# A change to a kernel

A Trainium2 kernel in raw Bass. Each change is traced through the code before it is run; then its result is given, and at the end why.

## The inputs

The reference program's inputs, by name, type and shape:

~~~text
L0_attn_x: float32 [8, 1024, 512]
L0_attn_W1: float32 [512, 3072]
L0_attn_b1: float32 [3072]
L0_attn_W2: float32 [1024, 512]
L0_attn_b2: float32 [512]
L0_attn_init_h: float32 [1024]
L0_ffn_gate_w: float32 [512, 32]
L0_ffn_shared_gate_w: float32 [512, 1024]
L0_ffn_shared_up_w: float32 [512, 1024]
L0_ffn_shared_down_w: float32 [1024, 512]
L0_ffn_routed_gate_w: float32 [32, 512, 1024]
L0_ffn_routed_up_w: float32 [32, 512, 1024]
L0_ffn_routed_down_w: float32 [32, 1024, 512]
~~~

## The kernel

This version passes the check below. Parts that the changes do not touch are left out, as marked.

~~~python
from contextlib import ExitStack
import concourse.bass as bass
from concourse import mybir
ALU = mybir.AluOpType
ACT = mybir.ActivationFunctionType
F32 = mybir.dt.float32
F32R = mybir.dt.float32r
BF16 = mybir.dt.bfloat16
I32 = mybir.dt.int32
U32 = mybir.dt.uint32
AX_X = mybir.AxisListType.X
P = 128
CHUNK = 512
TILES = CHUNK // P
EPS = 1e-5
class Shapes:
    def __init__(self, x, W1, gate_w, sgw):
        self.B, self.S, self.D = x.shape
        self.T = self.B * self.S
        self.KD = self.D // P
        self.DIN = W1.shape[1] // 3
        self.NB = self.DIN // P
        self.E = gate_w.shape[1]
        self.I = sgw.shape[1]
        self.NI = self.I // P
        self.NCH = self.T // CHUNK
        self.NT = self.T // P
        self.NS = self.NT + self.E
class Kit:
    def __init__(self, nc, ctx):
        self.nc, self.ctx, self.sems = nc, ctx, []
        ctx.callback(self.clear)
    def clear(self):
        if self.sems:
            self.nc.clear_and_free_semaphores(self.sems)
            self.nc.all_engine_barrier()
    def sb(self, name, shape, dt=F32):
        return self.ctx.enter_context(self.nc.sbuf_tensor(name, shape, dt))
    def ps(self, name, shape, dt=F32):
        return self.ctx.enter_context(self.nc.psum_tensor(name, shape, dt))
    def sem(self, name):
        self.sems.append(self.nc.alloc_semaphore(name))
        return self.sems[-1]
def settle(eng, settled):
    eng.sem_inc(settled, 1)
def matmul_pairs(pe, out, w, x, start, stop):
    pe.matmul(out, w[0], x[0], start=start, stop=False)
    pe.matmul(out, w[0], x[1], start=False, stop=False)
    return pe.matmul(out, w[1], x[0], start=False, stop=stop)
def round_hi(act, hi, raw, done):
    act.activation(hi, raw, ACT.Copy).then_inc(done, 1)
def leave_lo(eng, lo, raw, hi, done):
    eng.tensor_tensor(lo, raw, hi, ALU.subtract).then_inc(done, 1)
def at_least(eng, sem, value):
    if not isinstance(value, int) or value > 0:
        eng.wait_ge(sem, value)
def shared_sweep(nc, z, x, gate_w, sgw, suw, sdw, xT, xT_dram, xs_dram, ss_dram, onehot, ident, tok_dram,
                 slot, token, first_tile, b1, b1s, init_h, i0):
    NT, NS, T = z.NT, z.NS, z.T
    N = NT * z.E
    KD, NI, E, D, I, NCH = z.KD, z.NI, z.E, z.D, z.I, z.NCH
# ... lines 62 to 64 left out
    with ExitStack() as ctx:
# ... lines 66 to 69 left out
        QC = I // TILES
# ... lines 71 to 74 left out
        def part(key, hi_lo, src):
            stage = raw[len(order) % 2][:, 0:src.shape[1] * src.shape[2]]
            parts[key] = (hi_lo, src, stage.rearrange("p (a b) -> p a b", a=src.shape[1]))
            order.append(key)
        def down_part(n):
            ks = slice(n * NI // TILES, (n + 1) * NI // TILES)
            part(("down", n), [w[:, ks, :] for w in dnp], sdw.rearrange("(k p) d -> p k d", p=P)[:, ks, :])
# ... lines 82 to 106 left out
        TB = CHUNK // E
# ... lines 108 to 114 left out
        before = k.sb("before", [P, P], BF16)
# ... lines 116 to 134 left out
        def turned(c, q):
            if isinstance(c, int) and c == 0 and q > 0:
                return (psG[0], psG[1], psU[0])[q - 1][:].rearrange("p (k t) -> p k t", k=KD)
            return psT[:]
# ... lines 139 to 161 left out
        const_done = k.sem("const_done")
        settled = k.sem("settled1")
        rs_done = k.sem("rs_done")
        sort_const = k.sem("sort_const")
# ... lines 166 to 182 left out
        def chunks(eng, one):
            for j in range(2):
                one(j, j, 0, True, NCH > 2)
            if NCH > 4:
                with eng.Fori(1, NCH // 2 - 1) as it:
                    for j in range(2):
                        one(it * 2 + j, j, it, True, True)
            it = NCH // 2 - 1
            for j in range(2):
                one(it * 2 + j, j, it, j == 0, False)
        def nxt(c, j, it):
            return c + 1, 1 - j, it + j
        def nxt2(c, j, it):
            return c + 2, j, it + 1
        def weights(c, b, split):
            if isinstance(c, int) and c == 0:
                if b % 2 == 0 and b + 2 < NI:
                    split((0, b // 2 + 1))
                    split((1, b // 2 + 1))
                elif b % 2 == 1:
                    split(("down", b // 2))
        @block.sync
        def _(sp):
            def load(c, j, it):
                at_least(sp, xs_stored, (c - 1) * 16)
                sp.dma_start(x_in[:, j], x_v[c]).then_inc(x_loaded[j], 16)
            def store_xT(c, j, it):
                sp.wait_ge(xlo_done, (c + 1) * TILES)
                sp.dma_start(xT_dram[c], xT[j][:].bitcast(F32)).then_inc(xT_stored[j], 16)
            def store_xs(c, j, it):
                sp.wait_ge(xs_done, (c + 1) * TILES)
                sp.dma_start(xs_v[c], x_in[:, j]).then_inc(xs_stored, 16)
            def one(c, j, it, more, more2):
                if more2 and not (isinstance(c, int) and c == 0):
                    load(*nxt2(c, j, it))
                if more:
                    store_xT(*nxt(c, j, it))
                for q in range(TILES):
                    if q == TILES // 2 and more:
                        store_xs(*nxt(c, j, it))
                    sp.wait_ge(y_copied, c * TILES + q + 1)
                    sp.dma_start(ss_t[c * TILES + q][:, 0:D], y[:, q % 2]).then_inc(y_stored[q % 2], 16)
            load(0, 0, 0)
            for n, key in enumerate(order):
                at_least(sp, w_lo, n - 1)
                sp.dma_start(parts[key][2], parts[key][1]).then_inc(w_loaded[key], 16)
                if n == 1:
                    load(1, 1, 0)
                elif key == (1, TILES - 1):
                    store_xT(0, 0, 0)
                    store_xs(0, 0, 0)
                    if NCH > 2:
                        load(2, 0, 1)
            sp.wait_ge(sort_const, 4)
            sp.dma_start(tok_dram.rearrange("(s p) a -> s (p a)", p=P), fill[:]).then_inc(filled, 16)
            sp.dma_start(b1s[:], b1.rearrange("(g p) -> p g", p=P),
                         allow_slow_non_contiguous=True).then_inc(small, 16)
            sp.dma_start(i0[:], init_h.rearrange("(g p) -> p g", p=P),
                         allow_slow_non_contiguous=True).then_inc(small, 16)
            chunks(sp, one)
            sp.wait_ge(filled, 16)
            sp.wait_ge(small, 32)
            sp.wait_ge(xs_stored, 16 * NCH)
            for j in range(2):
                sp.wait_ge(xT_stored[j], 16 * (NCH // 2))
                sp.wait_ge(y_stored[j], 16 * (NCH * TILES // 2))
        @block.gpsimd
        def _(pool):
            pool.iota(iota_e[:], [[1, E]], base=0, channel_multiplier=0,
                      allow_small_or_imprecise_dtypes=True).then_inc(const_done, 1)
            pool.memset(eps[:], EPS).then_inc(const_done, 1)
            pool.memset(ident[:], 0.0).then_inc(const_done, 1)
            pool.wait_ge(const_done, 3)
            pool.affine_select(out=ident[:], in_=ident[:], compare_op=ALU.not_equal, fill=1.0, base=0,
                               pattern=[[-1, P]], channel_multiplier=1).then_inc(const_done, 1)
            def prep(c, j, it):
                pool.wait_ge(r0_done, c + 1)
                settle(pool, settled)
                pool.tensor_scalar(vr[:], mv[:, j, :, 1], EPS, None, ALU.add).then_inc(newton, 1)
                pool.wait_ge(newton, c * 5 + 1)
                pool.tensor_tensor(vrr[:], vr[:], r0[:], ALU.mult).then_inc(newton, 1)
                pool.wait_ge(newton, c * 5 + 2)
                pool.tensor_tensor(half[:], vrr[:], r0[:], ALU.mult).then_inc(newton, 1)
                pool.wait_ge(newton, c * 5 + 3)
                settle(pool, settled)
                pool.tensor_scalar(vr[:], half[:], -0.5, 1.5, ALU.mult, ALU.add).then_inc(newton, 1)
                pool.wait_ge(newton, c * 5 + 4)
                at_least(pool, xn_done, (c - 1) * TILES)
                at_least(pool, rs_done, c - 1)
                pool.tensor_tensor(rstd[:, j], vr[:], r0[:], ALU.mult).then_inc(newton, 1)
            def scale(c, j, it):
                pool.wait_ge(score_done, c + 1)
                pool.wait_ge(newton, c * 5 + 5)
                at_least(pool, xs_done, c * TILES)
                pool.tensor_tensor(rs[:], rstd[:, j], score[:], ALU.mult).then_inc(rs_done, 1)
                pool.wait_ge(rs_done, c + 1)
                pool.wait_ge(xn_done, (c + 1) * TILES)
                settle(pool, settled)
                for q in range(TILES):
                    pool.tensor_scalar(x_in[:, j, q], x_in[:, j, q], mv[:, j, q, 0:1], rs[:, q:q + 1],
                                       ALU.subtract, ALU.mult).then_inc(xs_done, 1)
            def one(c, j, it, more, more2):
                if more2:
                    prep(*nxt2(c, j, it))
                if more:
                    scale(*nxt(c, j, it))
            prep(0, 0, 0)
            pool.memset(before[:], 1.0).then_inc(sort_const, 1)
            pool.memset(ones[:], 1.0).then_inc(sort_const, 1)
            pool.memset(fill[:], T).then_inc(sort_const, 1)
            pool.iota(token[:], [[P, NT]], base=0, channel_multiplier=1).then_inc(sort_const, 1)
            pool.wait_ge(sort_const, 4)
            pool.affine_select(out=before[:], in_=before[:], compare_op=ALU.is_gt, fill=0.0, base=0,
                               pattern=[[1, P]], channel_multiplier=-1).then_inc(sort_const, 1)
            prep(1, 1, 0)
            scale(0, 0, 0)
            chunks(pool, one)
        @block.scalar
        def _(act):
            act.wait_ge(const_done, 4)
            def hi(key):
                act.wait_ge(w_loaded[key], 16)
                round_hi(act, parts[key][0][0], parts[key][2], w_hi)
            def roots(c, j, it):
                act.wait_ge(mv_done, (c + 1) * TILES)
                at_least(act, r0_done, c)
                act.activation(std[:], mv[:, j, :, 1], ACT.Sqrt, bias=eps[:, 0:1]).then_inc(std_done, 1)
            def x_hi(c, j, it, q):
                act.wait_ge(xpose_done, c * TILES + q + 1)
                if q == 0:
                    at_least(act, xT_stored[j], it * 16)
                    at_least(act, u_mm, (c - 1) * NI)
                act.activation(xT[j][:, 0, :, q * P:(q + 1) * P], turned(c, q), ACT.Copy).then_inc(xhi_done, 1)
            def scores(c, j, it):
                act.wait_ge(top_done, (c + 1) * TILES)
                at_least(act, rs_done, c)
                act.activation(score[:], top[:, :, 0], ACT.Sigmoid).then_inc(score_done, 1)
            def h_hi(c, b):
                act.wait_ge(h_done, c * NI + b + 1)
                if b == 0:
                    at_least(act, y_mm, c * TILES)
                act.activation(hT[:, 0, b], h[:, b % 2], ACT.Copy).then_inc(hhi_done, 1)
            def one(c, j, it, more, more2):
                for b in range(NI):
                    act.wait_ge(g_mm, c * NI + b + 1)
                    at_least(act, hhi_done, c * NI + b - 1)
                    at_least(act, hlo_done, c * NI + b - 1)
                    act.activation(h[:, b % 2], psG[b % 2][:], ACT.Silu).then_inc(sg_done, 1)
                    if b >= 1:
                        h_hi(c, b - 1)
                    if more and b % 2 == 0:
                        x_hi(*nxt(c, j, it), b // 2)
                    weights(c, b, hi)
                h_hi(c, NI - 1)
                if more2:
                    roots(*nxt2(c, j, it))
                for q in range(TILES):
                    act.wait_ge(y_mm, c * TILES + q + 1)
                    at_least(act, y_stored[q % 2], (c * (TILES // 2) + q // 2) * 16)
                    act.activation(y[:, q % 2], psY[q % 2][:], ACT.Copy).then_inc(y_copied, 1)
                    if more and q == 0:
                        scores(*nxt(c, j, it))
            roots(0, 0, 0)
            hi("router")
            for q in range(TILES):
                x_hi(0, 0, 0, q)
            hi((0, 0))
            hi((1, 0))
            roots(1, 1, 0)
            scores(0, 0, 0)
            chunks(act, one)
        @block.vector
        def _(dve):
            dve.wait_ge(const_done, 4)
            def lo(key):
                dve.wait_ge(w_hi, order.index(key) + 1)
                (hi_part, lo_part), _, raw_part = parts[key]
                leave_lo(dve, lo_part, raw_part, hi_part, w_lo)
            def stats_of(c, j, it, q):
                if q == 0:
                    dve.wait_ge(x_loaded[j], (it + 1) * 16)
                    at_least(dve, mv_done, c * TILES)
                dve.bn_stats(stats[:, q], x_in[:, j, q]).then_inc(stats_done, 1)
            def moments(c, j, it):
                dve.wait_ge(stats_done, (c + 1) * TILES)
                at_least(dve, xs_done, (c - 1) * TILES)
                at_least(dve, xn_done, (c - 1) * TILES)
                settle(dve, settled)
                for q in range(TILES):
                    dve.bn_aggr(mv[:, j, q], stats[:, q]).then_inc(mv_done, 1)
            def normalise(c, j, it):
                dve.wait_ge(std_done, c + 1)
                at_least(dve, newton, c * 5)
                dve.reciprocal(r0[:], std[:]).then_inc(r0_done, 1)
                dve.wait_ge(newton, c * 5 + 5)
                at_least(dve, xpose_done, c * TILES)
                for q in range(TILES):
                    dve.tensor_scalar(xn[:, q], x_in[:, j, q], mv[:, j, q, 0:1], rstd[:, j, q:q + 1],
                                      ALU.subtract, ALU.mult).then_inc(xn_done, 1)
            def x_lo(c, j, it, q):
                dve.wait_ge(xhi_done, c * TILES + q + 1)
                sl = slice(q * P, (q + 1) * P)
                dve.tensor_tensor(xT[j][:, 1, :, sl], turned(c, q), xT[j][:, 0, :, sl], ALU.subtract)\
                    .then_inc(xlo_done, 1)
            def experts_out(c, j, it):
                dve.wait_ge(logits_mm, c + 1)
                at_least(dve, hhi_done, c * NI - 1)
                at_least(dve, hlo_done, c * NI - 1)
                dve.tensor_copy(by_expert, psL[:]).then_inc(by_expert_done, 1)
            def route(c, j, it):
# ... lines 393 to 397 left out
                at_least(dve, score_done, c)
                settle(dve, settled)
                for q in range(TILES):
                    dve.max(top[:, q], logits[:, q]).then_inc(top_done, 1)
                dve.wait_ge(top_done, (c + 1) * TILES)
                at_least(dve, topf_done, c)
                settle(dve, settled)
                for q in range(TILES):
                    dve.max_index(topi[:, q], top[:, q], logits[:, q]).then_inc(topi_done, 1)
# ... lines 407 to 413 left out
            def h_mul(c, b):
                dve.wait_ge(sg_done, c * NI + b + 1)
                dve.wait_ge(u_mm, c * NI + b + 1)
                dve.tensor_tensor(h[:, b % 2], h[:, b % 2], psU[b % 2][:], ALU.mult).then_inc(h_done, 1)
            def h_lo(c, b):
                dve.wait_ge(hhi_done, c * NI + b + 1)
                dve.tensor_tensor(hT[:, 1, b], h[:, b % 2], hT[:, 0, b], ALU.subtract).then_inc(hlo_done, 1)
            steps = [0]
            def link(ins):
                steps[0] += 1
                ins.then_inc(sort_step, 1)
                dve.wait_ge(sort_step, steps[0])
            def counts(n):
                t0, t1 = pieces[n]
                dve.wait_ge(piece_mm, n + 1)
                dve.tensor_copy(tot[:, :, t0:t1], psY[n % 2][:, 0:(t1 - t0) * E].rearrange("p (t e) -> p e t", e=E))\
                    .then_inc(piece_read, 1)
# ... lines 431 to 464 left out
            def slots():
                link(dve.tensor_tensor(cand, cand, onehot[:], ALU.mult))
                link(dve.tensor_reduce(slot_f[:], cand, AX_X, ALU.add))
                link(dve.tensor_copy(slot[:], slot_f[:]))
# ... lines 469 to 491 left out
            def start(c):
                for q in range(TILES):
                    stats_of(c, c, 0, q)
                moments(c, c, 0)
# ... lines 496 to 508 left out
        def _(pe):
            pe.wait_ge(const_done, 4)
            def transposes(c, j, it, q):
                pe.wait_ge(xn_done, c * TILES + q + 1)
                if not (isinstance(c, int) and c == 0):
                    pe.wait_ge(xlo_done, c * TILES + q)
                    if q == 0:
                        pe.wait_ge(logits_done, c)
                for kb in range(KD):
                    mm = pe.transpose(turned(c, q)[:, kb, :], xn[:, q, kb * P:(kb + 1) * P], ident[:])
                mm.then_inc(xpose_done, 1)
            def router(c, j, it):
                pe.wait_ge(xlo_done, (c + 1) * TILES)
                at_least(pe, by_expert_done, c)
                for kb in range(KD):
                    for a in range(2):
                        mm = pe.matmul(psL[:], rt[:, kb].rearrange("p h e -> p (h e)"), xT[j][:, a, kb, :],
                                       start=(kb == 0 and a == 0), stop=(kb == KD - 1 and a == 1))
                mm.then_inc(logits_mm, 1)
            def turn_logits(c, j, it):
                pe.wait_ge(by_expert_done, c + 1)
                settle(pe, settled)
                for q in range(TILES):
                    mm = pe.transpose(by_token[:, q, :], by_expert[:, q * P:(q + 1) * P], ident[0:2 * E, 0:2 * E])
                mm.then_inc(by_token_done, 1)
# ... lines 534 to 585 left out
def recurrence_sweep(nc, z, xT, xT_dram, W1, b1s, W2, b2, i0, ss_dram, slot, token, tok_dram, first_tile,
                     starts):
    KD, NB, D, B, NCH = z.KD, z.NB, z.D, z.B, z.NCH
    CPS = z.S // CHUNK
    assert CPS == 2 and B >= 2
    UPS = CPS * NB
    ss_t = ss_dram.rearrange("(t p) d -> t p d", p=P)
    GI, GF, GH = 2, 1, 0
    SIGMOID_SET, TINY = "sigmoid_and_others", 1e-30
    with ExitStack() as ctx:
# ... lines 596 to 600 left out
        def w1_part(w, kb):
            return w.rearrange("p k (g n) -> p k g n", g=3)[:, :, :, kb * P:(kb + 1) * P]
# ... lines 603 to 644 left out
        table_written = k.sem("table_written")
        settled = k.sem("settled2")
        w1_loaded = [k.sem(f"w1_loaded{j}") for j in range(2)]
        w2_loaded = [k.sem(f"w2_loaded{j}") for j in range(2)]
        w1_hi, w1_lo, w2_hi, w2_lo = (k.sem(n) for n in ("w1_hi", "w1_lo", "w2_hi", "w2_lo"))
        def bias(g, kb):
            return b1s[:, g * NB + kb:g * NB + kb + 1]
        def bank(n, g):
            return gate[(3 * n + g) % 4]
        def sequences(eng, body):
            body(0, 0, True)
            with eng.Fori(1, B) as seq:
                body(seq * UPS, seq, False)
        block = ctx.enter_context(nc.Block())
        @block.sync
        def _(sp):
            def load_weights(kb):
                j = kb % 2
                at_least(sp, w2_lo, kb - 1)
                for kk in range(KD):
                    sp.dma_start(raw1[j][:, kk], w1_part(w1v, kb)[:, kk]).then_inc(w1_loaded[j], 16)
                sp.dma_start(raw2[j], w2v[:, kb, :]).then_inc(w2_loaded[j], 16)
            def load(c, j):
                sp.wait_ge(h_mm, (c - 1) * NB)
                sp.dma_start(xT[j][:].bitcast(F32), xT_dram[c - CPS]).then_inc(xT_loaded[j], 16)
            def store(c, place):
                for q in range(TILES):
                    sp.wait_ge(y_done, c * TILES + q + 1)
                    sp.dma_start(ss_t[place * TILES + q][:, D:2 * D], y[:, q]).then_inc(y_stored[q], 16)
            load_weights(0)
            sp.dma_start(b2row[:], b2.rearrange("(a n) -> a n", a=1)).then_inc(small, 16)
            for kb in range(1, NB):
                load_weights(kb)
            store(0, (B - 1) * CPS)
            load(2, 0)
            store(1, (B - 1) * CPS + 1)
            if B > 2:
                with sp.Fori(1, B - 1) as seq:
                    c0 = seq * CPS
                    load(c0 + 1, 1)
                    store(c0, c0 - CPS)
                    load(c0 + 2, 0)
                    store(c0 + 1, c0 + 1 - CPS)
            c0 = (B - 1) * CPS
            load(c0 + 1, 1)
            store(c0, c0 - CPS)
            store(c0 + 1, c0 + 1 - CPS)
            sp.wait_ge(table_written, 16 * z.NT)
            for q in range(TILES):
                sp.wait_ge(y_stored[q], 16 * NCH)
        @block.gpsimd
        def _(pool):
            pool.memset(one_row[:], 1.0).then_inc(rows_set, 1)
            pool.memset(tiny[:], TINY).then_inc(rows_set, 1)
            def tail(U, kb):
                pool.wait_ge(scan_done, U + 1)
                settle(pool, settled)
                pool.tensor_copy(state[:, kb:kb + 1], hs[:, CHUNK - 1:CHUNK]).then_inc(state_done, 1)
            def body(u0, seq, first):
                for n in range(UPS):
                    U, kb = u0 + n, n % NB
                    if first:
                        for t in range(n * z.NT // UPS, (n + 1) * z.NT // UPS):
                            pool.indirect_dma_start(
                                out=tok_dram, out_offset=bass.IndirectOffsetOnAxis(ap=slot[:, t:t + 1], axis=0),
                                in_=token[:, t:t + 1], in_offset=None).then_inc(table_written, 16)
                    tail(U, kb)
            sequences(pool, body)
        @block.scalar
        def _(act):
            act.preload_act_table_set(SIGMOID_SET)
            act.activation(i1[:], i0[:], ACT.Sigmoid).then_inc(init_done, 1)
            act.wait_ge(rows_set, 2)
            def split(U):
                act.wait_ge(scan_done, U + 1)
                act.wait_ge(out_mm, U)
                act.activation(hT[:, 0, :], hs[:], ACT.Copy).then_inc(hi_done, 1)
            def hi(kb):
                j, n = kb % 2, kb // 2 + 1
                act.wait_ge(w1_loaded[j], n * 16 * KD)
                round_hi(act, w1_part(w1[0][:], kb), raw1[j], w1_hi)
                act.wait_ge(w2_loaded[j], n * 16)
                round_hi(act, w2[0][:, kb, :], raw2[j], w2_hi)
            hi(0)
            hi(1)
            def body(u0, seq, first):
                act.preload_act_table_set(SIGMOID_SET)
                for n in range(UPS):
                    U, kb = u0 + n, n % NB
                    act.wait_ge(f_mm, U + 1)
                    act.wait_ge(df_done, U)
                    act.activation(lf[:], bank(n, 0)[:], ACT.Sigmoid, bias=bias(GF, kb)).then_inc(sf_done, 1)
                    if not (first and n == 0):
                        split(U - 1)
                    act.wait_ge(i_mm, U + 1)
                    act.activation(li[:], bank(n, 1)[:], ACT.Sigmoid, bias=bias(GI, kb)).then_inc(si_done, 1)
                    act.wait_ge(sf_done, U + 1)
                    act.activation(lf[:], lf[:], ACT.Ln, bias=tiny[:, 0:1]).then_inc(lnf_done, 1)
                    act.wait_ge(si_done, U + 1)
                    act.activation(li[:], li[:], ACT.Ln, bias=tiny[:, 0:1]).then_inc(lni_done, 1)
                    act.wait_ge(h_mm, U + 1)
                    act.wait_ge(bg_done, U)
                    act.activation(gh[:], bank(n, 2)[:], ACT.Sigmoid, bias=bias(GH, kb)).then_inc(sh_done, 1)
                    act.wait_ge(df_done, U + 1)
                    act.wait_ge(scan_done, U)
                    act.activation(qb[:], df[:], ACT.Sigmoid).then_inc(b_done, 1)
                    act.activation(pa[:], df[:], ACT.Sigmoid, scale=-1.0).then_inc(a_done, 1)
                    if first and n + 2 < NB:
                        hi(n + 2)
            sequences(act, body)
            split(B * UPS - 1)
        @block.vector
        def _(dve):
            dve.tensor_scalar(bh5[:], b1s[:, GH * NB:(GH + 1) * NB], 0.5, None, ALU.add).then_inc(consts, 1)
            dve.wait_ge(init_done, 1)
            dve.scalar_tensor_tensor(start[:], i0[:], 0.5, i1[:], ALU.add, ALU.max).then_inc(consts, 1)
            def scan(U, n):
                kb = n % NB
                dve.wait_ge(b_done, U + 1)
                dve.wait_ge(g_done, U + 1)
                dve.tensor_tensor(qb[:], qb[:], gh[:], ALU.mult).then_inc(bg_done, 1)
                dve.wait_ge(bg_done, U + 1)
                dve.wait_ge(a_done, U + 1)
                dve.wait_ge(state_done, U)
                dve.wait_ge(hi_done, U)
                dve.wait_ge(lo_done, U)
                first = start if n < NB else state
                dve.tensor_tensor_scan(hs[:], pa[:], qb[:], first[:, kb:kb + 1], ALU.mult, ALU.add)\
                    .then_inc(scan_done, 1)
            def split(U):
                dve.wait_ge(hi_done, U + 1)
                dve.tensor_tensor(hT[:, 1, :], hs[:], hT[:, 0, :], ALU.subtract).then_inc(lo_done, 1)
            def output(c):
                for q in range(TILES):
                    if q < TILES - 1:
                        dve.wait_ge(y_mm, c * (TILES - 1) + q + 1)
                    else:
                        dve.wait_ge(out_mm, (c + 1) * NB)
                    dve.wait_ge(y_stored[q], c * 16)
                    dve.tensor_tensor(y[:, q], psY[q][:], b2all[:], ALU.add).then_inc(y_done, 1)
            def lo(kb):
                j = kb % 2
                dve.wait_ge(w1_hi, kb + 1)
                leave_lo(dve, w1_part(w1[1][:], kb), raw1[j], w1_part(w1[0][:], kb), w1_lo)
                dve.wait_ge(w2_hi, kb + 1)
                leave_lo(dve, w2[1][:, kb, :], raw2[j], w2[0][:, kb, :], w2_lo)
            lo(0)
            dve.wait_ge(b2_mm, 1)
            dve.tensor_copy(b2all[:], psY[0][:]).then_inc(consts, 1)
            dve.wait_ge(consts, 3)
            lo(1)
            dve.tensor_copy(starts[:], first_tile[0:1, :]).then_inc(starts_done, 1)
            def body(u0, seq, first):
                for n in range(UPS):
                    U, kb = u0 + n, n % NB
                    lag = not (first and n == 0)
                    if lag:
                        scan(U - 1, (n - 1) % UPS)
                        split(U - 1)
                    dve.wait_ge(lnf_done, U + 1)
                    dve.scalar_tensor_tensor(lf[:], bank(n, 0)[:], bias(GF, kb), lf[:], ALU.add, ALU.min)\
                        .then_inc(logf_done, 1)
                    dve.wait_ge(lni_done, U + 1)
                    dve.scalar_tensor_tensor(li[:], bank(n, 1)[:], bias(GI, kb), li[:], ALU.add, ALU.min)\
                        .then_inc(logi_done, 1)
                    dve.wait_ge(logf_done, U + 1)
                    dve.wait_ge(logi_done, U + 1)
                    dve.wait_ge(a_done, U)
                    dve.wait_ge(b_done, U)
                    dve.tensor_tensor(df[:], li[:], lf[:], ALU.subtract).then_inc(df_done, 1)
                    dve.wait_ge(sh_done, U + 1)
                    dve.scalar_tensor_tensor(gh[:], bank(n, 2)[:], bh5[:, kb:kb + 1], gh[:], ALU.add, ALU.max)\
                        .then_inc(g_done, 1)
                    if first and n + 2 < NB:
                        lo(n + 2)
                    if kb == 0 and lag:
                        output(seq * CPS + n // NB - 1)
            sequences(dve, body)
            scan(B * UPS - 1, UPS - 1)
            split(B * UPS - 1)
            output(NCH - 1)
            dve.wait_ge(starts_done, 1)
        @block.tensor
        def _(pe):
            pe.wait_ge(small, 16)
            pe.wait_ge(rows_set, 1)
            pe.matmul(psY[0][:], one_row[:], b2row[:], start=True, stop=True).then_inc(b2_mm, 1)
            pe.wait_ge(consts, 3)
            def outputs(U, n, c):
                kb = n % NB
                pe.wait_ge(hi_done, U + 1)
                if isinstance(U, int) and U < NB:
                    pe.wait_ge(w2_lo, U + 1)
                if kb == 0:
                    pe.wait_ge(y_done, c * TILES)
                for q in range(TILES):
                    for w in w2:
                        pe.matmul(psY[q][:], hT[:, 0, q * P:(q + 1) * P], w[:, kb, :],
                                  start=kb == 0 and w is w2[0], stop=False)
                pe.wait_ge(lo_done, U + 1)
                for q in range(TILES):
                    mm = pe.matmul(psY[q][:], hT[:, 1, q * P:(q + 1) * P], w2[0][:, kb, :],
                                   start=False, stop=kb == NB - 1)
                    if kb == NB - 1 and q < TILES - 1:
                        mm.then_inc(y_mm, 1)
                mm.then_inc(out_mm, 1)
            def gate_mm(n, g, third, j, done):
                kb = n % NB
                cols = slice(third * z.DIN + kb * P, third * z.DIN + (kb + 1) * P)
                for kk in range(KD):
                    mm = matmul_pairs(pe, bank(n, g)[:], (w1[0][:, kk, cols], w1[1][:, kk, cols]),
                                      (xT[j][:, 0, kk, :], xT[j][:, 1, kk, :]), kk == 0, kk == KD - 1)
                mm.then_inc(done, 1)
            def body(u0, seq, first):
                for n in range(UPS):
                    U, kb, j = u0 + n, n % NB, n // NB
                    if kb == 0:
                        at_least(pe, xT_loaded[j], seq * 16)
                    if first and n < NB:
                        pe.wait_ge(w1_lo, n + 1)
                    if not (first and n < 2):
                        pe.wait_ge(g_done, U - 1)
                    gate_mm(n, 0, GF, j, f_mm)
                    pe.wait_ge(logf_done, U)
                    gate_mm(n, 1, GI, j, i_mm)
                    pe.wait_ge(logi_done, U)
                    gate_mm(n, 2, GH, j, h_mm)
                    if not (first and n == 0):
                        outputs(U - 1, (n - 1) % UPS, seq * CPS + (n - 1) // NB)
            sequences(pe, body)
            outputs(B * UPS - 1, UPS - 1, NCH - 1)
def routed_sweep(nc, z, x, rgw, ruw, rdw, xs_dram, ss_dram, tok_dram, starts, ident, out):
    KD, NI, D, E, NS, NT, T = z.KD, z.NI, z.D, z.E, z.NS, z.NT, z.T
    HALF = z.I // 2
    KH = NI // 2
    PARTS = 6
    G0, U0, G1, U1, D0, D1 = range(PARTS)
    x_rows = x.rearrange("b s d -> (b s) d")
    out_rows = out.rearrange("b s d -> (b s) d")
    with ExitStack() as ctx:
        k = Kit(nc, ctx)
        raw = [k.sb(f"raw{q}", [P, 4, 512]) for q in range(PARTS)]
        whi = [k.sb(f"whi{q}", [P, 4, 512], F32R) for q in range(PARTS)]
        wlo = [k.sb(f"wlo{q}", [P, 4, 512], F32R) for q in range(PARTS)]
        xg = k.sb("xg", [P, D])
        xT = k.sb("txT", [P, 2, KD, P], F32R)
        sg = [k.sb(f"tsg{n}", [P, HALF]) for n in range(2)]
        h = [k.sb(f"th{n}", [P, HALF]) for n in range(2)]
        hT = [k.sb(f"thT{n}", [P, 2, KH, P], F32R) for n in range(2)]
        ss = k.sb("shared_and_s", [P, 2 * D])
        xr = k.sb("xr", [P, D])
        zb = k.sb("zb", [P, D])
        yo = k.sb("yo", [P, D])
        back_i = k.sb("back_i", [NS, P], I32)
        back = k.sb("back", [NS, P])
        clipped = k.sb("clipped", [P, NS])
        gather_at = k.sb("gather_at", [P, NS + NT + 2], I32)
        scatter_at = k.sb("scatter_at", [P, NS + NT + 2], I32)
        at_next = k.sb("at_next", [P, 1], I32)
        at_this = k.sb("at_this", [P, 1], I32)
        at_out = k.sb("at_out", [P, 1], I32)
        psG = [k.ps(f"tG{n}", [P, HALF]) for n in range(2)]
        psU = [k.ps(f"tU{n}", [P, HALF]) for n in range(2)]
        psX = k.ps("tX", [P, KD, P])
        psH = [k.ps(f"tH{n}", [P, KH, P]) for n in range(2)]
        psY = k.ps("tY", [P, D])
        raw_loaded = [k.sem(f"raw_loaded{q}") for q in range(PARTS)]
        whi_done = [k.sem(f"whi_done{q}") for q in range(PARTS)]
        wlo_done = [k.sem(f"wlo_done{q}") for q in range(PARTS)]
        settled = k.sem("settled")
        returned = k.sem("returned")
        back_done = k.sem("back_done")
        turned_table = k.sem("turned_table")
        table = k.sem("table")
        xg_loaded = k.sem("xg_loaded")
        xr_loaded = k.sem("xr_loaded")
        ss_loaded = k.sem("ss_loaded")
        out_stored = k.sem("out_stored")
        turned_x = k.sem("turned_x")
        xhi = k.sem("txhi")
        xlo = k.sem("txlo")
        at_next_done = k.sem("at_next_done")
        at_this_done = k.sem("at_this_done")
        at_out_done = k.sem("at_out_done")
        zs_done = k.sem("zs_done")
        yo_done = k.sem("yo_done")
        hhi = [k.sem(f"thhi{n}") for n in range(2)]
        used = [k.sem(f"used{q}") for q in range(PARTS)]
        sg_done = [k.sem(f"tsg_done{n}") for n in range(2)]
        h_done = [k.sem(f"th_done{n}") for n in range(2)]
        turned_h = [k.sem(f"turned_h{n}") for n in range(2)]
        hlo = [k.sem(f"thlo{n}") for n in range(2)]
        z_done = k.sem("z_done")
        zm_done = k.sem("zm_done")
        yo_free = k.sem("yo_free")
        block = ctx.enter_context(nc.Block())
        def experts(eng, tile):
            def expert(e, split):
                t0 = eng.value_load(starts[0:1, bass.ds(e, 1)], min_val=0, max_val=NS - 1)
                t1 = eng.value_load(starts[0:1, bass.ds(e + 1, 1)], min_val=1, max_val=NS)
                with eng.If(t1 > t0 + 1):
                    tile(t0, e, False)
                    with eng.If(t1 > t0 + 2):
                        tile(t0 + 1, e, False)
                        with eng.If(t1 > t0 + 3):
                            with eng.Fori(2, NT) as r:
                                with eng.If(t1 > t0 + r + 1):
                                    tile(t0 + r, e, False)
                tile(t1 - 1, e, split)
            with eng.Fori(0, E - 1) as e:
                expert(e, True)
            expert(E - 1, False)
        def part(q, e):
            if q < D0:
                w = (rgw, ruw)[q % 2][e].rearrange("(k p) i -> p k i", p=P)
                return w[:, :, (q // 2) * HALF:(q // 2 + 1) * HALF]
            return rdw[e].rearrange("(k p) d -> p k d", p=P)[:, (q - D0) * KH:(q - D0 + 1) * KH, :]
        @block.sync
        def _(sp):
            sp.dma_start(back_i[:], tok_dram.rearrange("(s p) a -> s (p a)", p=P)).then_inc(returned, 16)
            for q in range(PARTS):
                if q == 1:
                    sp.wait_ge(xg_loaded, 16)
                sp.dma_start(raw[q][:], part(q, 0)).then_inc(raw_loaded[q], 16)
            with sp.Fori(1, E) as e:
                for q in range(PARTS):
                    sp.wait_ge(wlo_done[q], e)
                    sp.dma_start(raw[q][:], part(q, e)).then_inc(raw_loaded[q], 16)
        def split_hi(act, q, e):
            act.wait_ge(raw_loaded[q], (e + 1) * 16)
            act.activation(whi[q][:], raw[q][:], ACT.Copy).then_inc(whi_done[q], 1)
        def split_lo(dve, q, e):
            dve.wait_ge(whi_done[q], e + 1)
            dve.tensor_tensor(wlo[q][:], raw[q][:], whi[q][:], ALU.subtract).then_inc(wlo_done[q], 1)
        @block.gpsimd
        def _(pool):
            pool.sem_inc(yo_free, 1)
            def fetch(dst, src, at, done):
                pool.indirect_dma_start(out=dst, out_offset=None, in_=src,
                                        in_offset=bass.IndirectOffsetOnAxis(ap=at, axis=0)).then_inc(done, 16)
            pool.wait_ge(table, 4)
            for t in range(2):
                at_least(pool, xg_loaded, t * 16)
                pool.tensor_copy(at_next[:], gather_at[:, t:t + 1]).then_inc(at_next_done, 1)
                pool.wait_ge(at_next_done, t + 1)
                at_least(pool, turned_x, t)
                fetch(xg[:], xs_dram, at_next[:], xg_loaded)
            def tile(t, e, split):
                pool.tensor_copy(at_this[:], gather_at[:, bass.ds(t, 1)]).then_inc(at_this_done, 1)
                pool.wait_ge(at_this_done, t + 1)
                settle(pool, settled)
                fetch(ss[:], ss_dram, at_this[:], ss_loaded)
                fetch(xr[:], x_rows, at_this[:], xr_loaded)
                pool.wait_ge(xg_loaded, (t + 2) * 16)
                settle(pool, settled)
                pool.tensor_copy(at_next[:], gather_at[:, bass.ds(t + 2, 1)]).then_inc(at_next_done, 1)
                pool.wait_ge(at_next_done, t + 3)
                pool.wait_ge(turned_x, t + 2)
                settle(pool, settled)
                fetch(xg[:], xs_dram, at_next[:], xg_loaded)
                pool.wait_ge(yo_done, t + 1)
                settle(pool, settled)
                pool.tensor_copy(at_out[:], scatter_at[:, bass.ds(t, 1)]).then_inc(at_out_done, 1)
                pool.wait_ge(at_out_done, t + 1)
                settle(pool, settled)
                pool.indirect_dma_start(out=out_rows, out_offset=bass.IndirectOffsetOnAxis(ap=at_out[:], axis=0),
                                        in_=yo[:], in_offset=None, bounds_check=T - 1,
                                        oob_is_err=False).then_inc(out_stored, 16)
                pool.wait_ge(out_stored, (t + 1) * 16)
                pool.sem_inc(yo_free, 1)
            experts(pool, tile)
            total = pool.value_load(starts[0:1, E:E + 1], min_val=1, max_val=NS)
            pool.wait_ge(xg_loaded, (total + 2) * 16)
            settle(pool, settled)
            pool.memset(at_out[:], 0).then_inc(at_out_done, 1)
        @block.scalar
        def _(act):
            for n in range(2):
                act.sem_inc(sg_done[n], 1)
            def x_hi(t):
                act.wait_ge(turned_x, t + 1)
                act.wait_ge(used[U1], t + 1)
                act.activation(xT[:, 0], psX[:], ACT.Copy).then_inc(xhi, 1)
            split_hi(act, G0, 0)
            x_hi(0)
            for q in (U0, G1, U1, D0, D1):
                split_hi(act, q, 0)
            def tile(t, e, split):
                def silu(n):
                    act.wait_ge(used[(G0, G1)[n]], t + 2)
                    act.wait_ge(h_done[n], t + 1)
                    act.activation(sg[n][:], psG[n][:], ACT.Silu).then_inc(sg_done[n], 1)
                def h_hi(n):
                    act.wait_ge(turned_h[n], t + 2)
                    act.wait_ge(used[(D0, D1)[n]], t + 1)
                    act.activation(hT[n][:, 0], psH[n][:], ACT.Copy).then_inc(hhi[n], 1)
                def hi(q):
                    if split:
                        act.wait_ge(used[q], t + 2)
                        split_hi(act, q, e + 1)
                silu(0)
                hi(G0)
                hi(U0)
                silu(1)
                h_hi(0)
                hi(G1)
                x_hi(t + 1)
                hi(U1)
                h_hi(1)
                hi(D0)
                act.wait_ge(z_done, t + 2)
                act.activation(zb[:], zb[:], ACT.Silu).then_inc(zs_done, 1)
                hi(D1)
            experts(act, tile)
        @block.vector
        def _(dve):
            for n in range(2):
                dve.sem_inc(h_done[n], 1)
                dve.sem_inc(hlo[n], 1)
            dve.sem_inc(z_done, 1)
            dve.sem_inc(zm_done, 1)
            def x_lo(t):
                dve.wait_ge(xhi, t + 1)
                dve.tensor_tensor(xT[:, 1], psX[:], xT[:, 0], ALU.subtract).then_inc(xlo, 1)
            dve.wait_ge(returned, 16)
            dve.tensor_copy(back[:], back_i[:]).then_inc(back_done, 1)
            dve.wait_ge(turned_table, 1)
            dve.tensor_copy(scatter_at[:, 0:NS], psY[:, 0:NS]).then_inc(table, 1)
            dve.tensor_scalar(clipped[:], psY[:, 0:NS], float(T - 1), None, ALU.min).then_inc(table, 1)
            dve.memset(gather_at[:, NS:NS + 2], 0).then_inc(table, 1)
            dve.wait_ge(table, 3)
            dve.tensor_copy(gather_at[:, 0:NS], clipped[:]).then_inc(table, 1)
            split_lo(dve, G0, 0)
            x_lo(0)
            for q in (U0, G1, U1, D0, D1):
                split_lo(dve, q, 0)
            def tile(t, e, split):
                def h_mul(n):
                    dve.wait_ge(sg_done[n], t + 2)
                    dve.wait_ge(used[(U0, U1)[n]], t + 2)
                    dve.wait_ge(turned_h[n], t + 1)
                    dve.tensor_tensor(h[n][:], sg[n][:], psU[n][:], ALU.mult).then_inc(h_done[n], 1)
                def h_lo(n):
                    dve.wait_ge(hhi[n], t + 1)
                    dve.tensor_tensor(hT[n][:, 1], psH[n][:], hT[n][:, 0], ALU.subtract).then_inc(hlo[n], 1)
                def lo(q):
                    if split:
                        split_lo(dve, q, e + 1)
                lo(G0)
                h_mul(0)
                lo(U0)
                h_lo(0)
                h_mul(1)
                lo(G1)
                x_lo(t + 1)
                h_lo(1)
                lo(U1)
                dve.wait_ge(used[D1], t + 2)
                dve.wait_ge(ss_loaded, (t + 1) * 16)
                dve.wait_ge(zm_done, t + 1)
                dve.tensor_tensor(zb[:], psY[:], ss[:, 0:D], ALU.add).then_inc(z_done, 1)
                lo(D0)
                dve.wait_ge(zs_done, t + 1)
                dve.wait_ge(yo_free, t + 1)
                dve.tensor_tensor(yo[:], zb[:], ss[:, D:2 * D], ALU.mult).then_inc(zm_done, 1)
                dve.wait_ge(zm_done, t + 2)
                dve.wait_ge(xr_loaded, (t + 1) * 16)
                dve.tensor_tensor(yo[:], yo[:], xr[:], ALU.add).then_inc(yo_done, 1)
                lo(D1)
            experts(dve, tile)
        @block.tensor
        def _(pe):
            for q in range(PARTS):
                pe.sem_inc(used[q], 1)
            for n in range(2):
                pe.sem_inc(turned_h[n], 1)
            def turn_x(t):
                pe.wait_ge(xg_loaded, (t + 1) * 16)
                at_least(pe, xlo, t)
                for kb in range(KD):
                    mm = pe.transpose(psX[:, kb, :], xg[:, kb * P:(kb + 1) * P], ident[:])
                mm.then_inc(turned_x, 1)
            pe.wait_ge(back_done, 1)
            pe.transpose(psY[:, 0:NS], back[:], ident[0:NS, 0:NS]).then_inc(turned_table, 1)
            pe.wait_ge(table, 2)
            turn_x(0)
            def tile(t, e, split):
                def up(q, bank, freed):
                    pe.wait_ge(wlo_done[q], e + 1)
                    pe.wait_ge(freed, t + 1)
                    for kb in range(KD):
                        mm = matmul_pairs(pe, bank[:], (xT[:, 0, kb, :], xT[:, 1, kb, :]),
                                          (whi[q][:, kb, :], wlo[q][:, kb, :]), kb == 0, kb == KD - 1)
                    mm.then_inc(used[q], 1)
                def turn_h(n):
                    pe.wait_ge(h_done[n], t + 2)
                    pe.wait_ge(hlo[n], t + 1)
                    for kb in range(KH):
                        mm = pe.transpose(psH[n][:, kb, :], h[n][:, kb * P:(kb + 1) * P], ident[:])
                    mm.then_inc(turned_h[n], 1)
                def down(n, lows, blocks):
                    q = (D0, D1)[n]
                    for kb in blocks:
                        for w in (whi[q],) if lows else (whi[q], wlo[q]):
                            mm = pe.matmul(psY[:], hT[n][:, int(lows), kb, :], w[:, kb, :],
                                           start=n == 0 and kb == 0 and not lows and w is whi[q],
                                           stop=n == 1 and kb == KH - 1 and lows)
                    return mm
                pe.wait_ge(xlo, t + 1)
                up(G0, psG[0], sg_done[0])
                up(U0, psU[0], h_done[0])
                up(G1, psG[1], sg_done[1])
                turn_h(0)
                up(U1, psU[1], h_done[1])
                turn_x(t + 1)
                pe.wait_ge(wlo_done[D0], e + 1)
                pe.wait_ge(hlo[0], t + 2)
                pe.wait_ge(z_done, t + 1)
                down(0, False, range(KH))
                turn_h(1)
                down(0, True, range(KH)).then_inc(used[D0], 1)
                pe.wait_ge(wlo_done[D1], e + 1)
                pe.wait_ge(hhi[1], t + 1)
                down(1, False, range(KH))
                pe.wait_ge(hlo[1], t + 2)
                down(1, True, range(KH)).then_inc(used[D1], 1)
            experts(pe, tile)
def moe_recurrent_kernel(nc, x, W1, b1, W2, b2, init_h, gate_w, sgw, suw, sdw, rgw, ruw, rdw, out):
    z = Shapes(x, W1, gate_w, sgw)
    xT_dram = nc.dram_tensor("xT_dram", [z.NCH, P, 2, z.KD, CHUNK], F32).ap()
    xs_dram = nc.dram_tensor("xs_dram", [z.T, z.D], F32).ap()
    ss_dram = nc.dram_tensor("ss_dram", [z.T, 2 * z.D], F32).ap()
    tok_dram = nc.dram_tensor("tok_dram", [z.NS * P, 1], I32).ap()
    with ExitStack() as ctx:
        k = Kit(nc, ctx)
        ident = k.sb("ident", [P, P])
        b1s = k.sb("b1s", [P, 3 * z.NB])
        i0 = k.sb("init_h_by_channel", [P, z.NB])
        slot = k.sb("slot", [P, z.NT], I32)
        token = k.sb("token", [P, z.NT], I32)
        first_tile = k.sb("first_tile", [P, z.E + 1])
        starts = k.sb("starts", [1, z.E + 1], I32)
        transposed = k.ctx.enter_context(ExitStack())
        xT = [transposed.enter_context(nc.sbuf_tensor(f"xT{j}", [P, 2, z.KD, CHUNK], F32R)) for j in range(2)]
        with nc.sbuf_tensor("onehot", [P, z.NT, z.E], BF16) as onehot:
            shared_sweep(nc, z, x, gate_w, sgw, suw, sdw, xT, xT_dram, xs_dram, ss_dram, onehot, ident,
                         tok_dram, slot, token, first_tile, b1, b1s, init_h, i0)
        recurrence_sweep(nc, z, xT, xT_dram, W1, b1s, W2, b2, i0, ss_dram, slot, token, tok_dram, first_tile,
                         starts)
        transposed.close()
        routed_sweep(nc, z, x, rgw, ruw, rdw, xs_dram, ss_dram, tok_dram, starts, ident, out)
_INS = ["L0_attn_x", "L0_attn_W1", "L0_attn_b1", "L0_attn_W2", "L0_attn_b2", "L0_attn_init_h",
        "L0_ffn_gate_w", "L0_ffn_shared_gate_w", "L0_ffn_shared_up_w", "L0_ffn_shared_down_w",
        "L0_ffn_routed_gate_w", "L0_ffn_routed_up_w", "L0_ffn_routed_down_w"]
def kernel(**inputs):
    import numpy as np
    import concourse.bacc as bacc
    from concourse.bass_utils import run_bass_kernel_spmd
    nc = bacc.Bacc("TRN2", target_bir_lowering=False, num_devices=1)
    arrays, args = {}, []
    for name in _INS:
        a = np.ascontiguousarray(inputs[name])
        arrays[f"in_{name}"] = a
        args.append(nc.dram_tensor(f"in_{name}", a.shape, mybir.dt.from_np(a.dtype), kind="ExternalInput").ap())
    args.append(nc.dram_tensor("out_0", inputs["L0_attn_x"].shape, F32, kind="ExternalOutput").ap())
    moe_recurrent_kernel(nc, *args)
    r = run_bass_kernel_spmd(nc, [arrays], core_ids=[0])
    return r.results[0]["out_0"]
~~~

## The check

Each version is built for the chip and then run in the instruction-level simulator with its race detector on. The run must end, and the outputs must be finite and agree with the reference within bounds. A version can fail by a data race, a semaphore race, a deadlock, NaN or inf, wrong values, a read of memory that it has not written, or a refusal by the build. The simulator fills memory that was never written with NaN and refuses most reads of bytes that still belong to an earlier tile. The race detector takes semaphore waits and drains, with what follows from them, as order. Queue order serves between TensorE's matmuls and transposes, except in the row-tile case below; on another engine it does not order a compute instruction's write after an earlier compute instruction's read, whatever the distance. It also counts as data races, when nothing orders them, two engines on one PSUM bank and 32-partition quadrant, reads included; two matmuls from different row tiles of one tiling mode into one bank and quadrant; and two Pool instructions in which different Q7 cores both read or both write the same 16 partitions, the cores being counted from each operand's start partition. A wait on an engine's compute instruction covers its earlier compute instructions. Most reads of SBUF or PSUM bytes last written under another tensor's name are refused, padding included.

## Change 1, to the kernel above

~~~diff
--- before.py
+++ after.py
@@ -936,7 +936,6 @@
         hlo = [k.sem(f"thlo{n}") for n in range(2)]
         z_done = k.sem("z_done")
         zm_done = k.sem("zm_done")
-        yo_free = k.sem("yo_free")
         block = ctx.enter_context(nc.Block())
         def experts(eng, tile):
             def expert(e, split):
@@ -978,7 +977,6 @@
             dve.tensor_tensor(wlo[q][:], raw[q][:], whi[q][:], ALU.subtract).then_inc(wlo_done[q], 1)
         @block.gpsimd
         def _(pool):
-            pool.sem_inc(yo_free, 1)
             def fetch(dst, src, at, done):
                 pool.indirect_dma_start(out=dst, out_offset=None, in_=src,
                                         in_offset=bass.IndirectOffsetOnAxis(ap=at, axis=0)).then_inc(done, 16)
@@ -1004,17 +1002,21 @@
                 fetch(xg[:], xs_dram, at_next[:], xg_loaded)
                 pool.wait_ge(yo_done, t + 1)
                 settle(pool, settled)
+                pool.wait_ge(out_stored, (t + 1) * 16)
+                settle(pool, settled)
                 pool.tensor_copy(at_out[:], scatter_at[:, bass.ds(t, 1)]).then_inc(at_out_done, 1)
                 pool.wait_ge(at_out_done, t + 1)
                 settle(pool, settled)
                 pool.indirect_dma_start(out=out_rows, out_offset=bass.IndirectOffsetOnAxis(ap=at_out[:], axis=0),
                                         in_=yo[:], in_offset=None, bounds_check=T - 1,
                                         oob_is_err=False).then_inc(out_stored, 16)
-                pool.wait_ge(out_stored, (t + 1) * 16)
-                pool.sem_inc(yo_free, 1)
+            fetch(yo[:], x_rows, at_next[:], out_stored)
+            pool.wait_ge(out_stored, 16)
             experts(pool, tile)
             total = pool.value_load(starts[0:1, E:E + 1], min_val=1, max_val=NS)
             pool.wait_ge(xg_loaded, (total + 2) * 16)
+            settle(pool, settled)
+            pool.wait_ge(out_stored, (total + 1) * 16)
             settle(pool, settled)
             pool.memset(at_out[:], 0).then_inc(at_out_done, 1)
         @block.scalar
@@ -1105,7 +1107,7 @@
                 dve.tensor_tensor(zb[:], psY[:], ss[:, 0:D], ALU.add).then_inc(z_done, 1)
                 lo(D0)
                 dve.wait_ge(zs_done, t + 1)
-                dve.wait_ge(yo_free, t + 1)
+                dve.wait_ge(out_stored, (t + 1) * 16)
                 dve.tensor_tensor(yo[:], zb[:], ss[:, D:2 * D], ALU.mult).then_inc(zm_done, 1)
                 dve.wait_ge(zm_done, t + 2)
                 dve.wait_ge(xr_loaded, (t + 1) * 16)
~~~

### Trace

1. The hunks in order.
 - Hunk 1 drops semaphore `yo_free`.
 - Hunk 2 drops Pool's opening `sem_inc(yo_free, 1)`.
 - Hunk 3, in Pool's `tile`, moves the `out_stored` wait from after the store to before the `at_out` copy, with a `settle`, and drops the `yo_free` increment.
 - The same hunk adds a priming gather into `yo` from `x_rows` through `at_next`, counted on `out_stored` and waited to 16. After `experts` it adds a wait for `(total + 1) * 16`.
 - Hunk 4 makes Vector wait on `out_stored` at `(t + 1) * 16` before it writes `yo`.

2. Names. `yo_free` had its allocation, two Pool increments and one Vector wait; all four are gone, so no stale reference remains in the printed code.

3. Counts. The priming gather brings `out_stored` to 16, and store t brings it to (t+2)*16.
 - t=0: Pool and Vector wait for 16 (priming); the store gives 32.
 - t=1: both wait for 32, that is store 0; the store gives 48.
 - t=5: both wait for 96, that is store 4.
 - Last, t=total-1: both wait for total*16; the store gives (total+1)*16, the value of the final wait.
 No count is one short or one over.

4. Can different increments meet one wait? The Trainium skill warns that two DMAs in flight on one semaphore can fill each other's count. Store t is issued only after `pool.wait_ge(out_stored, (t + 1) * 16)`, so store t-1 has fully landed. Store 0 follows `pool.wait_ge(out_stored, 16)`. One DMA at a time is in flight on this semaphore. Vector's wait for t cannot be met by store t either, because that store needs `yo_done` at t+1, which comes after Vector's wait. Closed.

5. Is the priming gather legal, and are its indices ready? It is `[P, D]` fp32 from fp32 rows, issued from Pool, the same form as the `xr` fetch. `at_next` holds `gather_at[:, 1:2]`, copied after `table` reached 4 and waited by `at_next_done` at 2. Those values are clipped to T-1, so the rows are in range. `x_rows` is an input. The second `xg` fetch may still read `at_next` alongside it; both only read. `at_next` is next written in tile 0, after `out_stored` 16 and `xg_loaded` 32. Closed.

6. Does the priming write collide in `yo`? Vector's first write of `yo` follows its wait for 16, so the gather has landed. `out_stored` stands between them, and it is a completion count. The gathered data is overwritten whole by `tensor_tensor(yo[:], zb[:], ...)` before anything reads it, so no value leaks.

7. `yo` in later tiles. Vector's write for t=1 must follow store 0's read: 32 covers it. It must also follow Vector's own earlier read in `tensor_tensor(yo[:], yo[:], xr[:], ...)`, which queue order does not cover. Store 0 was issued after Pool's `yo_done` wait at 1, and its completion is what gives 32, so the chain covers that read too.

8. `at_out`. The copy for t overwrites indices that store t-1 reads. Pool now leaves tile t-1 with that store in flight, but the copy sits behind the moved wait at (t+1)*16. At the end, `memset(at_out[:], 0)` follows the wait for (total+1)*16. With total=10: priming plus ten stores is 176, and the wait is 176. Closed.

9. What else relied on the removed end-of-tile wait? Pool enters tile t+1 having waited `yo_done` at t+1, but not for store t.
 - `at_this` is rewritten at once. Its readers, the `ss` and `xr` fetches of t, are complete because Vector waited `ss_loaded` and `xr_loaded` before raising `yo_done`.
 - `ss` and `xr` are overwritten by the new fetches. Vector's reads of both precede or are that `yo_done` instruction, and a wait covers earlier ones.
 - `xg` and `at_next` keep their own waits on `turned_x` and `xg_loaded`.
 Two stores to `out_rows` still never overlap, since each waits for the one before.

10. Cycle? Vector t needs store t-1 complete; that needs `yo_done` t, already raised. Pool's store t needs `yo_done` t+1 and store t-1. Both point backwards. The priming gather needs only `at_next`, so Pool reaches `experts`. The early wait before the `If` blocks runs once, outside any branch.

11. End of kernel. Every `out_stored` increment is waited by Pool before the block ends, so the semaphore clear in `Kit.clear` finds none outstanding. SBUF does not grow, and one semaphore is saved.

12. Weighing: no fault was found. The riskiest new access is the `at_out` copy while the prior store may still read its indices, closed by the moved `pool.wait_ge(out_stored, (t + 1) * 16)`. Next comes the priming write of `yo`, closed by Vector's wait on the same semaphore. The forecast is a pass.

Verdict before the run: it passes the check (chance of passing: 90 in 100).

### Result

The version passed the check. It also gave the right result on a Trainium2 chip.

## Why change 1 passed

A near version failed with a data race:

~~~text
RaceCondition: Single-core race (core 0)
WRITE(at_next) without proper synchronization with prior op READ(at_next) that updates out_stored to 16, but this WRITE only waited on out_stored >= 0 since its last clear or decrement (116 increments before that are not counted).
Prior Instruction I-8156 :  PL DMACopy out=[dt.float32@yo_set:[[512, 128], [1, 512]]] in=[dt.float32@in_L0_attn_x_set:[[512, 8192], [1, 512]], dt.int32@at_next_set:[[1, 128], [1, 1]], R[Pool_last_index_8154]] queue=qPoolDynamic mode=Copy oob_is_err=True cce_op=AluOpType.bypass single_packet=False ant_dge_precooked=False  update:S[out_stored]+=16
[cut]
~~~

From that version to this one:

~~~diff
--- before.py
+++ after.py
@@ -1003,4 +1003,6 @@
                 pool.wait_ge(yo_done, t + 1)
                 settle(pool, settled)
+                pool.wait_ge(out_stored, (t + 1) * 16)
+                settle(pool, settled)
                 pool.tensor_copy(at_out[:], scatter_at[:, bass.ds(t, 1)]).then_inc(at_out_done, 1)
                 pool.wait_ge(at_out_done, t + 1)
@@ -1010,4 +1012,5 @@
                                         oob_is_err=False).then_inc(out_stored, 16)
             fetch(yo[:], x_rows, at_next[:], out_stored)
+            pool.wait_ge(out_stored, 16)
             experts(pool, tile)
             total = pool.value_load(starts[0:1, E:E + 1], min_val=1, max_val=NS)
~~~

The place most easily broken is the priming gather `fetch(yo[:], x_rows, at_next[:], out_stored)`, which reads its row indices from `at_next` while in flight. Tile 0 soon rewrites that buffer with `pool.tensor_copy(at_next[:], gather_at[:, bass.ds(t + 2, 1)])`. The waits ahead of the copy there, `at_this_done` at 1 and `xg_loaded` at 32, cover other work and not this gather. `pool.wait_ge(out_stored, 16)` right after the gather covers it.

The near version lacks that line, and its message names exactly this pair: a WRITE of `at_next` against I-8156, whose operands are `yo`, `in_L0_attn_x` and `at_next`, with only `out_stored >= 0` waited. The deciding rule is in the Trainium skill: only a DMA's full completion count shows that it is done, and issue order on the queue does not.

The other added wait, `pool.wait_ge(out_stored, (t + 1) * 16)` ahead of the `at_out` copy, comes after the `at_next` write in tile 0, so it could not cure that message. It orders the copy after store t-1 directly. By the code that pair is ordered without it too: Pool has just waited for `yo_done` at t+1, and Vector raises that only after its own `dve.wait_ge(out_stored, (t + 1) * 16)`, so store t-1 has landed. A version with this wait alone left out was not run. In the kernel before the change, the wait after the store protected `at_out`, and there was no priming gather.

The trace in hindsight. The forecast was right. Step 5 decided it: it noted that `at_next` "is next written in tile 0, after `out_stored` 16 and `xg_loaded` 32", which is the pair the near version's message names. Step 8 closed the `at_out` pair with the moved wait, without noting that the `yo_done` wait before it already orders that pair through Vector's `out_stored` wait, and step 4 showed that one DMA at a time counts on `out_stored`. The counts hold on recount: 96 at t=5 is store 4, and 176 for total=10 is the priming gather plus ten stores. Step 12 ranked `at_out` as the riskiest access and left `at_next` out, though step 5 had closed it. The pass settles the doubts on legality of the gather and on a cycle. No step rested on left-out lines.

To carry over. When an indirect DMA is added that reads its indices from a reused buffer, find the next write of that index buffer, not only of the data buffer, and check that this write is ordered after that DMA's completion, for example because the engine that makes it has first waited for that DMA's full completion count, or for a signal that another engine raised after waiting for it.
